# A change to a kernel

A Trainium2 kernel in Tile for eight cores. Each change is traced through the code before it is run; then its result is given, and at the end why.

## The inputs

The reference program's inputs, by name, type and shape, before any split over the cores:

~~~text
x: bfloat16 [4, 384, 64, 64]
L0_conv_ln_w: bfloat16 [384]
L0_conv_ln_b: bfloat16 [384]
L0_conv_in_proj_w: bfloat16 [1536, 384]
L0_conv_conv_w: bfloat16 [768, 1, 4]
L0_conv_conv_b: bfloat16 [768]
L0_conv_x_proj_w: bfloat16 [56, 768]
L0_conv_dt_w: bfloat16 [768, 24]
L0_conv_dt_b: bfloat16 [768]
L0_conv_A_log: bfloat16 [768, 16]
L0_conv_D: bfloat16 [768]
L0_conv_out_proj_w: bfloat16 [384, 768]
L1_conv_w_qkv: bfloat16 [1152, 384]
L1_conv_b_qkv: bfloat16 [1152]
L1_conv_w_proj: bfloat16 [384, 384]
L1_conv_b_proj: bfloat16 [384]
L1_conv_rel_bias: bfloat16 [12, 7, 7]
~~~

## The kernel

This version passes the check below. Parts that the changes do not touch are left out, as marked.

~~~python
from concourse import mybir
import concourse.bass as bass
from concourse.kernels.custom_comms.operand import DstId, remote_transfer
from concourse.libnrt import (
    TRN2_NUM_CORES_PER_NODE as NODE,
    PhysicalAddress,
    get_dma_mask_from_physical,
    logical_to_physical_core_id,
)
from concourse.masks import make_identity
BF = mybir.dt.bfloat16
F32 = mybir.dt.float32
# ... lines 13 to 15 left out
T = 512
# ... lines 17 to 38 left out
def kernel(tc, ins, outs):
    nc = tc.nc
    out = outs[0]
    V, S, G, PE = nc.vector, nc.scalar, nc.gpsimd, nc.tensor
# ... lines 43 to 87 left out
    v_dram = nc.dram_tensor("v_dram", [2660, 12 * 33], BF)
    with tc.sbuf_pool(name="const", bufs=1) as cp, tc.sbuf_pool(name="big", bufs=1) as bigp:
# ... lines 90 to 152 left out
        with tc.sbuf_pool(name="prep", bufs=1) as wp, tc.psum_pool(name="prepps", bufs=2) as pp:
# ... lines 154 to 170 left out
            def raw(name, shape, src, eng):
                t = wp.tile(shape, BF, name=name)
                eng.dma_start(out=t[:], in_=src)
                return t
            def vec3(name, src, eng, n=3):
                return raw(name + "_bf", [128, n], src.rearrange("(t p) -> p t", p=128), eng)
# ... lines 177 to 312 left out
        ):
# ... lines 314 to 437 left out
            def f_conv(k, i, m0=0, m1=4):
# ... lines 439 to 441 left out
                for kk in range(m0, m1):
                    PE.matmul(ps[:], lhsT=cwd[:, i, kk, :], rhs=st[k]["xb"][:, i, kk : kk + T], start=(kk == 0), stop=(kk == 3))
# ... lines 444 to 588 left out
            def f_pox(k):
                pt = p1.tile([128, 3, T], BF, tag="pt", name="pt")
                st[k]["pt"] = pt
                swap(pt[:], st[k]["own"][:])
            def f_resp(k, c):
# ... lines 594 to 598 left out
                PE.matmul(ps[:], lhsT=ident[:], rhs=d["pt"][:, c, :], start=False, stop=True)
# ... lines 600 to 631 left out
            def e_hc(j, m, eng):
# ... lines 633 to 637 left out
                eng.tensor_tensor(out=h[:, sl, :], in0=h[:, sl, :], in1=st[k]["Cb", n // 4][:, sl, :], op=ALU.mult)
# ... lines 639 to 649 left out
            def unit(f, p, i, a, m):
                at(a, f, p, i, 0, m)
                at(a + 1, f, p, i, m, 4)
# ... lines 653 to 659 left out
            def place_pre1(b0, p):
# ... lines 661 to 665 left out
                for i in range(3):
                    unit(f_inp, p, i, b0 + 16 + 2 * i, 2)
                    at(b0 + 18 + 2 * i, f_xb, p, i)
                    unit(f_inp, p, 3 + i, b0 + 22 + 2 * i, 2)
                    at(b0 + 24 + 2 * i, f_zr, p, i)
                at(b0 + 31, f_zsv, p)
                for i in range(3):
                    unit(f_conv, p, i, b0 + (29, 31, 32)[i], (2, 3, 2)[i])
# ... lines 674 to 715 left out
            for i in range(3):
                unit(f_conv, 1, i, 5 + 2 * i, 2)
# ... lines 718 to 723 left out
            for i in range(3):
                unit(f_inp, 0, 3 + i, 13 + 2 * i, 2)
                at(15 + 2 * i, f_zv, 0, i)
                unit(f_inp, 1, 3 + i, 19 + 2 * i, 2)
# ... lines 728 to 823 left out
            with tc.manual_schedule():
# ... lines 825 to 961 left out
                for c in range(3):
                    PE.matmul(rp[c], lhsT=ident[:], rhs=d["pt"][:, c, :], start=False, stop=True)
# ... lines 964 to 969 left out
        with (
# ... lines 971 to 974 left out
            tc.psum_pool(name="pT", bufs=1) as pT,
            tc.psum_pool(name="pO", bufs=1) as pO,
            tc.psum_pool(name="pM", bufs=2) as pM,
        ):
# ... lines 979 to 1037 left out
            def bank(spare, name):
                if isinstance(spare, tuple):
                    return spare[0].tile([128, 512], F32, tag=spare[1], name=name)
                return pS.tile([128, 512], F32, tag="S", name=name) if spare else pM.tile([128, 512], F32, tag="m", name=name)
            def v_blk(i, spare=False):
                m = min(128, 2660 - i * 128)
                ps = bank(spare, "psV")
                for k in range(3):
                    PE.matmul(ps[0:m, 0:384], lhsT=xpf[:, k, i * 128 : i * 128 + m], rhs=wqs[:, k, 768:1152],
                              start=(k == 0), stop=(k == 2))
                yield
                t = vts[i % len(vts)]
                S.copy(out=t[0:m, :, 0:32], in_=ps[0:m, 0:384].rearrange("p (h c) -> p h c", c=32))
                nc.sync.dma_start(out=v_dram[i * 128 : i * 128 + m, :], in_=t[0:m].rearrange("p h c -> p (h c)"))
            def q_blk(bi, i, spare=False):
                r0, QR, QC = bands[bi]
                nt = 32 // QC
                if i == 0:
                    ctx["Q", bi] = a2.tile([128, 3, nt, 2, 64], BF, tag="Q", name="Q")
                ps = bank(spare, "psQ")
                for k in range(3):
                    PE.matmul(ps[:, 0 : QR * 64], lhsT=wqs[:, k, i * 128 : (i + 1) * 128],
                              rhs=xp[:, k, 3 + r0 : 3 + r0 + QR, 3:67], start=(k == 0), stop=(k == 2))
                yield
                pv = ps[:, 0 : QR * 64].rearrange("p (a c s b) -> p a c s b", c=nt, s=2, b=QC)
                for ab in range(2):
                    o = ctx["Q", bi][:, i, :, ab, :].rearrange("p c (a b) -> p a c b", b=QC)
                    V.tensor_scalar(out=o, in0=pv[:, :, :, ab, :], scalar1=SC, scalar2=bq[:, i : i + 1], op0=ALU.mult,
                                    op1=ALU.add)
            def k_blk(i, k0, nk, spare=False, eng=None):
                ps = bank(spare, "psK")
                for k in range(3):
                    PE.matmul(ps[:, 0 : nk * 70], lhsT=wqs[:, k, 384 + i * 128 : 384 + (i + 1) * 128],
                              rhs=xp[:, k, k0 : k0 + nk, :], start=(k == 0), stop=(k == 2))
                yield
                o, src = K[:, i, k0 : k0 + nk, :], ps[:, 0 : nk * 70].rearrange("p (a b) -> p a b", b=70)
                (eng or S.copy)(out=o, in_=src)
            def v_win(bi, t):
                r0, QR, QC = bands[bi]
                KR, KC = (QR + 6) // 2, QC + 6
                Vw = a3.tile([128, 2, 2, 12, 33], BF, tag="Vw", name="Vw")
                ctx["Vw", bi, t] = Vw
                for ab in range(2):
                    for j in range(2):
                        off = ((r0 + KR * j) * 70 + t * 2 * QC + QC * ab) * VE
                        src = bass.AP(tensor=vflat.tensor, offset=vflat.offset + off,
                                      ap=[[70 * VE, KR], [VE, KC], [1, VE]])
                        nc.sync.dma_start(out=Vw[0 : KR * KC, ab, j].rearrange("p h c -> p (h c)"), in_=src)
# ... lines 1086 to 1100 left out
            def stage_e(u):
                bi, t, g = groups[u]
                r0, QR, QC = bands[bi]
                ks = (QR + 6) * (QC + 6)
                bmt = bm[0 if QR == 8 else 1]
                P = a3.tile([128, 4, ks], BF, tag="P", name="P")
                sn = a2.tile([128, 4, ks], F32, tag="sn", name="sn")
                nm = a3.tile([128, 4], F32, tag="nm", name="nm")
                ctx["P", u] = P
                for hh, ps in enumerate(ctx.pop(("S", u))):
                    V.tensor_tensor_reduce(out=sn[:, hh, :], in0=ps[:], in1=bmt[:, g * 4 + hh, :], scale=-1.0,
                                           scalar=3.0e38, op0=ALU.add, op1=ALU.min, accum_out=nm[:, hh : hh + 1])
                    S.activation(out=P[:, hh, :], in_=sn[:, hh, :], func=AF.Exp, scale=-1.0, bias=nm[:, hh : hh + 1])
            def stage_t(u):
# ... lines 1115 to 1118 left out
                pt_ps = pT.tile([128, 4, 2, 128], BF, tag="pt", name="pt_ps")
# ... lines 1120 to 1122 left out
                ctx["pt", u] = pt_ps
            def stage_c(u):
# ... lines 1125 to 1129 left out
                V.tensor_copy(PTt[0:kh], ctx.pop(("pt", u))[0:kh])
            def stage_v(u):
# ... lines 1132 to 1136 left out
                if g == 0:
                    ctx["O"] = pO.tile([128, 12, 33], F32, tag="O", name="O")
                O = ctx["O"]
                for hh in range(4):
                    hd = g * 4 + hh
                    for j in range(2):
                        for ab in range(2):
                            PE.matmul(O[64 * ab : 64 * ab + 64, hd, :], lhsT=PTt[0:kh, hh, j, 64 * ab : 64 * ab + 64],
                                      rhs=Vw[0:kh, ab, j, hd, :], start=(j == 0), stop=(j == 1))
            def norm(bi, t):
                O = ctx.pop("O")
                ri = a2.tile([128, 12], F32, tag="ri", name="ri")
                V.reciprocal(ri[:], O[:, :, 32])
                On = a2.tile([128, 384], BF, tag="On", name="On")
                V.tensor_tensor(out=On[:].rearrange("p (h c) -> p h c", c=32), in0=O[:, :, 0:32],
# ... lines 1152 to 1210 left out
                                rows = out[b0:4, 128 * sl.start : 128 * sl.stop].rearrange("t p (h a) b -> p h t a b", h=2)
                                nc.sync.dma_start(
                                    out=rows[:, h, :, r0 : r0 + QR, :].rearrange("p t a b -> p t (a b)"),
                                    in_=ev[:, 2 * b0 + h : 8 : 2, sl.start],
                                )
                    elif arm.logical % 8 == 0:
                        for b in bs:
                            rows = out[b].rearrange("(t p) (h a) b -> p h t a b", p=128, h=2)
                            for h in range(2):
                                nc.sync.dma_start(
                                    out=rows[:, h, :, r0 : r0 + QR, :].rearrange("p t a b -> p t (a b)"),
                                    in_=ev[:, 2 * b + h],
                                )
            def new_rows(bi):
                r0, QR, QC = bands[bi]
                return (0, QR + 6) if bi == 0 else (r0 + 6, QR)
            def v_range(bi):
                k0, nk = new_rows(bi)
                return range(0 if bi == 0 else (k0 * 70 + 127) // 128, min(21, ((k0 + nk) * 70 + 127) // 128))
            NU = len(groups)
            early, units = {}, {}
            pend = []
            def flush(n):
                while len(pend) > n:
                    for _ in pend.pop(0):
                        pass
            def flush_act():
                late = [g for g in pend if g.__name__ == "q_blk"]
                for g in [g for g in pend if g.__name__ != "q_blk"]:
                    for _ in g:
                        pass
                pend[:] = late
            def unit(gen, room=1):
                flush(room)
                next(gen)
                pend.append(gen)
            load = {}
            def place(u, f, *args, w):
                units.setdefault(u, []).append((f, args))
                load[u] = load.get(u, 0) + w
            for bi in range(len(bands)):
                nt = 32 // bands[bi][2]
                u0 = first[bi]
                for t in range(nt):
                    w = first[bi, t] + 2
                    early.setdefault(w + 3, []).append((norm, (bi, t)))
                    place(w + 3, o_tr, bi, t, w=400)
                    if (bi, t) != (0, 0):
                        early.setdefault(first[bi, t] - 3, []).append((v_win, (bi, t)))
                end = u0 + 3 * nt
                for c in range(3):
                    place(end + 3 + (c if bands[bi][1] == 8 else 0), proj, bi, c, w=(3 if bi < len(bands) - 1 else 4) * 64 * bands[bi][1])
                if bi < 2:
                    for b, d in enumerate((8, 10, 11, 13)):
                        early.setdefault(end + d, []).append((store, (bi, (b,))))
                else:
                    early.setdefault(end + (8 if bi == 2 else 6), []).append((store, (bi,)))
            queue = []
            for bi in range(1, len(bands)):
                u0, u1 = first[bi - 1], first[bi]
                k0, nk = new_rows(bi)
                queue += [(1, u1 - 5, 1152, v_blk, (i,)) for i in v_range(bi)]
                queue += [(1, u1 - 2, 840, k_blk, (i, r, 4)) for i in range(3) for r in range(k0, k0 + nk, 4)]
                queue += [(max(u0, 1), u1 - 2, 192 * bands[bi][1], q_blk, (bi, i)) for i in range(3)]
            end = first[len(bands) - 1] - 1
            mean = (sum(n[2] for n in queue) + sum(load.get(u, 0) for u in range(end))) / end
            for u in range(end):
                while queue:
                    ready = [n for n in queue if n[0] <= u]
                    due = [n for n in queue if n[1] <= u]
                    behind = sum(load.get(v, 0) for v in range(u + 1)) - mean * (u + 1)
                    if due:
                        n = due[0]
                    elif ready and behind + ready[0][2] / 2 <= 0 and load.get(u, 0) < 1.5 * mean:
                        n = ready[0]
                    else:
                        break
                    queue.remove(n)
                    place(u, n[3], *n[4], w=n[2])
            with tc.manual_schedule(engines={mybir.EngineType.PE, mybir.EngineType.DVE, mybir.EngineType.Activation, mybir.EngineType.SP}):
# ... lines 1291 to 1315 stand in the diff
                    for f, args in early.get(u, ()):
                        f(*args)
                    if 1 < u < NU:
                        stage_e(u)
                    flush(0)
                    if u == 4:
                        psp = p_bias(bvb)
                    elif u == 5:
                        V.tensor_tensor(out=bp[:], in0=psp[:, 0:3], in1=bproj[:], op=ALU.add)
                    if 0 <= u - 1 < NU:
                        stage_t(u - 1)
                        stage_c(u - 1)
                    if 0 <= u - 2 < NU:
                        stage_v(u - 2)
                    here = units.get(u, ())
                    for f, args in here[:1]:
                        unit(f(*args))
                    if 0 < u < NU - 1:
                        stage_s(u + 1)
                    for f, args in here[1:]:
                        unit(f(*args))
                    if not here and u < NU - 1 or u == NU + 1:
                        ps = pM.tile([128, 512], F32, tag="m", name="warm_ps")
                        for _ in range(2):
                            PE.matmul(ps[:], lhsT=ident[:], rhs=wqs[:, 0, 0:512], start=True, stop=True)
class _Tagged:
    def __init__(self, pool, tag):
        self.pool, self.tag = pool, tag
    def tile(self, shape, dtype, tag=None, name=None):
        return self.pool.tile(shape, dtype, tag=self.tag, name=name)
~~~

## The check

Each version is built for the chip and then run in the instruction-level simulator with its race detector on. The run must end, and the outputs must be finite and agree with the reference within bounds. A version can fail by a data race, a semaphore race, a deadlock, NaN or inf, wrong values, a read of memory that it has not written, or a refusal by the build. The simulator fills memory that was never written with NaN and refuses most reads of bytes that still belong to an earlier tile. Tile gives a tile its slot at its first write; tiles of one tag take their slots in the order in which the code first writes them, while other ready work may be reordered; a deadlock over slots is found when the kernel is built. The race detector takes semaphore waits and drains, with what follows from them, as order. Queue order serves between TensorE's matmuls and transposes, except in the row-tile case below; on another engine it does not order a compute instruction's write after an earlier compute instruction's read, whatever the distance. It also counts as data races, when nothing orders them, two engines on one PSUM bank and 32-partition quadrant, reads included; two matmuls from different row tiles of one tiling mode into one bank and quadrant; and two Pool instructions in which different Q7 cores both read or both write the same 16 partitions, the cores being counted from each operand's start partition. A wait on an engine's compute instruction covers its earlier compute instructions. Most reads of SBUF or PSUM bytes last written under another tensor's name are refused, padding included.

## Change 1, to the kernel above

~~~diff
--- before.py
+++ after.py
@@ -1291,25 +1291,35 @@
                 bvb = q_bias()
                 x_rows(XE, 38)
                 vs = list(v_range(0))
-                for i in vs:
-                    unit(v_blk(i, True), 3)
-                def kk(i, spare):
-                    unit(k_blk(i, 0, 7, spare, V.tensor_copy))
-                    unit(k_blk(i, 7, 7, spare, V.tensor_copy if i == 0 else None))
-                kk(0, True)
-                unit(q_blk(0, 0, True))
-                v_win(0, 0)
-                kk(1, False)
+                def kb(i, j, bank=True, eng=None):
+                    unit(k_blk(i, 7 * j, 7, bank, eng), 2)
+                def vb(n, spare=True):
+                    for i in vs[:n]:
+                        unit(v_blk(i, spare), 2)
+                    del vs[:n]
+                vb(2)
+                kb(0, 0, True, V.tensor_copy)
+                kb(0, 1, True, V.tensor_copy)
+                unit(q_blk(0, 0, True), 2)
+                vb(2, False)
                 flush(0)
                 stage_s(0)
-                unit(q_blk(0, 1))
+                kb(1, 0, (pT, "pt"), V.tensor_copy)
+                vb(1, False)
+                kb(1, 1, (pO, "O"), V.tensor_copy)
+                vb(1, False)
+                flush(0)
                 stage_e(0)
-                unit(k_blk(2, 0, 7, (pT, "pt")))
-                unit(k_blk(2, 7, 7, (pO, "O")))
+                unit(q_blk(0, 1), 1)
+                vb(len(vs), False)
+                v_win(0, 0)
                 flush(0)
                 stage_s(1)
+                kb(2, 0, (pT, "pt"))
+                kb(2, 1, (pO, "O"))
+                flush(0)
+                stage_e(1)
                 unit(q_blk(0, 2))
-                stage_e(1)
                 flush(0)
                 for u in range(max(max(early), max(units)) + 2):
                     flush_act()
~~~

### Trace

1. The diff has one hunk, in the start-up of the `manual_schedule` block.
 - `for i in vs: unit(v_blk(i, True), 3)` and `kk` go. `kb` and `vb` come, both with `room` 2.
 - `vb(2)`, `kb(0, *)` and `q_blk(0, 0, True)` use pool tag "S" of `pS`. `vb(2, False)` uses tag "m" of `pM` (`bufs=2`).
 - After `stage_s(0)`, `kb(1, 0)` takes `pT` "pt", `kb(1, 1)` takes `pO` "O", and two single `vb(1, False)` take "m". Then come `flush(0)` and `stage_e(0)`.
 - `unit(q_blk(0, 1), 1)` and `vb(len(vs), False)` use "m". `v_win(0, 0)` moves to after them and before the `flush(0)`.
 - After `stage_s(1)`, `kb(2, *)` use "pt" and "O". `stage_e(1)` moves ahead of `q_blk(0, 2)`.
 - Memory touched includes `K`, the `Q` tile, `vts`, `v_dram`, `Vw`, and PSUM. No semaphore is written by hand.

2. Sizes come first. The K blocks `7 * j` with 7 rows, j = 0 and 1, cover 14 rows, so `QR + 6` = 14 and QR = 8. `q_blk` writes `c (a b)` into 64 positions, so QR * QC = 64 and QC = 8, with nt = 4. `v_range(0)` ends at min(21, (14 * 70 + 127) // 128) = 1107 // 128 = 8. So `vs` is 0 to 7. The new calls take 2 + 2 + 1 + 1 + 2 = 8 blocks, and none is dropped or repeated.

3. `pend` is run by hand. `unit` does `flush(room)`, then `next(gen)`, then appends. `next` emits only what stands before `yield`, which is the matmuls. The copy and, for `v_blk`, the DMA to `v_dram` are emitted when the generator is drained.
 - v0, v1: pend [v0, v1], S tiles 1 and 2.
 - k(0,0): pend [v0, v1, k00]. k(0,1): `flush(2)` drains v0; pend [v1, k00, k01], S tile 4.
 - q00: drains v1; pend [k00, k01, q00].
 - v2: drains k00; pend [k01, q00, v2]. v3: drains k01; pend [q00, v2, v3].
 - `flush(0)` drains all, so Q and K of i = 0 are written before `stage_s(0)`.

4. Middle trip, after `stage_s(0)`: k10 in "pt", v4 in "m", k11 in "O" gives pend [k10, v4, k11]. v5 drains k10. `flush(0)` drains v4, k11 and v5. Only two "m" tiles are open at once. A tile of [128, 512] F32 is 2048 bytes per partition, the same as `pt_ps` at 4 * 2 * 128 * 2 and one bank as the Trainium skill's PSUM page sizes it; `O` at 12 * 33 * 4 = 1584 also fits. No space question remains here.

5. Last trip: `unit(q_blk(0, 1), 1)` leaves pend [q01]. `vb(len(vs), False)` evaluates `len(vs)` = 2. For v6, `flush(2)` sees one entry and drains nothing; pend [q01, v6]. For v7, `flush(2)` sees two entries and again drains nothing; pend [q01, v6, v7]. Then `del vs[:n]`. At this point neither v6 nor v7 has passed its `yield`.

6. Does this over-subscribe "m" into a deadlock? Three "m" tiles are open on two slots, so v7's first matmul waits for the slot of q01 or of v6. The slot of q01 is freed by `V.tensor_scalar` of q01, which needs only q01's matmuls, already ahead on PE, and earlier DVE work: k10, k11 and the DVE part of `stage_e(0)`. Those need `stage_s(0)` and earlier matmuls, all ahead of v7 on PE. No DVE instruction ahead of q01's evacuation waits for v7, so no cycle shows in the printed lines. A stall results, not a hang.

7. Does `v_win(0, 0)` read rows already written? The call stands between `vb(len(vs), False)` and `flush(0)`. It reads, with r0 = 0, KR = 7, KC = 14, t = 0, rows `(r0 + KR * j) * 70 + QC * ab` onward in steps `[[70 * VE, KR], [VE, KC], [1, VE]]`. Taking `VE` as the 12 * 33 row of `v_dram`:
 - j = 0, ab = 0: first row 0; last row 6 * 70 + 13 = 433.
 - j = 1, ab = 0: first row 490; last row 490 + 420 + 13 = 923.
 - j = 1, ab = 1: first row 498; last row 498 + 420 + 13 = 931.
 
 Block v5 ends at row 767. v6 holds rows 768 to 895 and v7 rows 896 to 1023. Image row 11 starts at 770, row 12 at 840, row 13 at 910. So the j = 1 windows need rows 770 to 791, 840 to 861 and 910 to 931 from v6 and v7.

8. Who has written those rows? The only printed writer is `nc.sync.dma_start(out=v_dram[i * 128 : i * 128 + m, :], ...)`, after the `yield` of `v_blk`. For i = 6 and 7 it is emitted by the `flush(0)` that follows `v_win(0, 0)`. A dependency found by access history can order the later write behind this read, but cannot make the read wait for a write not yet traced. SP is among the manually scheduled engines, so its order stays too. The lines that define `vflat` and any filling of `v_dram` are left out; no printed line fills it.

9. Contrast with the old order: all eight v blocks came first, then `kk(0, True)` and `q_blk(0, 0, True)` with room 1, so by `v_win(0, 0)` at most two entries were pending, k and q. All v DMAs had been emitted. The removed guard was that drain.

10. Are the consequences masked? `Vw` partitions 77 to 97 within `kh` = 98 for j = 1 (from image row 11, local row 4, partition 56 on) are used by `stage_v` as `rhs=Vw[0:kh, ab, j, hd, :]`. A zero or tiny weight does not cancel NaN. Correction to the partition figure: local row 4 starts at 4 * 14 = 56, so partitions 56 to 97 are affected.

11. Remaining places. `stage_s(1)` follows a `flush(0)` that emits q01, and k10 and k11 are already out. `kb(2, *)` is flushed before `stage_e(1)`, and `q_blk(0, 2)` before the loop's `stage_s(2)` at u = 1. The "pt" and "O" tiles are drained before `stage_t(0)` and `stage_v(0)`. Each of these closes on a printed `flush(0)`.

12. Weighing. The slot stall in "m" shows no cycle. The certain fault on every schedule is `v_win(0, 0)` loading rows of v6 and v7 before their DMA exists in the program. The forecast is a read of `v_dram` that was never written; the same bytes could instead be reported as NaN, since the simulator fills them so, and a build deadlock over "m" is a smaller possibility.

Verdict before the run: it reads memory that it has not written, or goes out of bounds (chance of passing: 4 in 100).

### Result

The version produced NaN or inf.

~~~text
concourse.bass_interp.WorkerFailure: Worker process crashed during simulation: 1 (exit code 1), 2 (exit code 1), 3 (exit code 1), 4 (exit code 1), 5 (exit code 1), 6 (exit code 1), 7 (exit code 1), 8 (exit code 1)
Worker 1 raised bass_rust.NonfiniteError: v_dram has 16632 nan elements, 42.857142857142854%
(The other workers' errors are in this exception's `raised`, and on stderr.)
~~~

## Trying a fix

Step 8 already found it. The message's 16632 NaN elements are 42 rows of 396, and 42.857% is 42 of 98: exactly partitions 56 to 97 of a j = 1 window, the rows of v6 and v7. `v_win(0, 0)` must follow the `flush(0)` that emits both writes.

~~~diff
--- before.py
+++ after.py
@@ -1313,6 +1313,6 @@
                 unit(q_blk(0, 1), 1)
                 vb(len(vs), False)
+                flush(0)
                 v_win(0, 0)
-                flush(0)
                 stage_s(1)
                 kb(2, 0, (pT, "pt"))
~~~

All eight `v_dram` writes now stand before the window reads, so the reads can depend on them. The later `v_win(0, 1)` at u = 0 also follows them. SP waits only for the copies of v6 and v7, and `stage_v(0)` comes at u = 2. The third "m" tile built and closes no visible cycle. What remains is a fault in the moved K or Q blocks that the NaN hid; each printed reader follows a flush, so that is small. Chance of passing: 90 in 100.

The patched version passed the check.

The pass confirms the order: both stores are emitted before the window is read. The patch cures the fault and gives up only issuing the load ahead of the drain. The forecast's "SP waits only for the copies of v6 and v7" is false: the window reads also wait for stores into `v_dram` to land. "`v_win(0, 1)` at u = 0" rests on `first`, left out. The patched version was not run on a chip.

## Why change 1 failed

The rule, from the code, is that a store not yet emitted cannot precede a read already emitted: `unit` runs a generator only to its `yield`, and the store to `v_dram` stands behind it. Before the change, every v block had been drained by the time of `v_win(0, 0)`: v0 to v3 by the later v blocks' own `unit` calls with room 3, and v4 to v7 by the two K calls of `kk(0, True)` with room 1.

On a chip the load would also be issued before those stores and bring leftover DRAM bytes into `Vw`, which `stage_v` multiplies: harm, shown by the code (not run).

The trace in hindsight. The cause was found. Steps 5, 7 and 8 decided it, and they hold. What was forecast as a read of unwritten memory is reported as NaN in `v_dram`, the alternative that step 12 named.

Step 10 is false in "partitions 77 to 97", corrected there to 56 to 97.

Step 7 took `VE` as 396 and step 8 left a filling of `v_dram` open; the message bears out both readings. `kh` = 98 in step 10 rested on left-out lines. The stall over "m" in step 6 is no deadlock: the patched version opens the same three tiles and passes.

To carry over. When a change moves a load among generators that finish late, list which ones are still pending at the load and compare the rows it reads with the stores already emitted.
